# A change to a kernel

A Trainium2 kernel in Tile. Each change is traced through the code before it is run; then its result is given, and at the end why.

## The inputs

The reference program's inputs, by name, type and shape:

~~~text
L0_attn_x: float32 [8, 1024, 256]
L0_attn_Mq: float32 [256, 512]
L0_attn_Mk: float32 [256, 512]
L0_attn_Mv: float32 [256, 256]
L0_ffn_w_gate: float32 [704, 256]
L0_ffn_w_up: float32 [704, 256]
L0_ffn_w_down: float32 [256, 704]
L1_attn_w_qkv: float32 [256, 768]
L1_attn_b_qkv: float32 [768]
L1_attn_g_q: float32 [16]
L1_attn_be_q: float32 [16]
L1_attn_g_k: float32 [16]
L1_attn_be_k: float32 [16]
L1_attn_w_proj: float32 [256, 256]
L1_attn_b_proj: float32 [256]
L1_ffn_W: float32 [256, 256]
L1_ffn_b: float32 [256]
L1_ffn_R: float32 [8, 256]
L1_ffn_A: float32 [8, 16, 256]
L1_ffn_B: float32 [8, 256, 16]
~~~

## The kernel

This version passes the check below. Parts that the changes do not touch are left out, as marked.

~~~python
from contextlib import ExitStack
import concourse.bass as bass
import concourse.tile as tile
from concourse import mybir
from concourse.masks import make_identity
from concourse._compat import with_exitstack
F32 = mybir.dt.float32
F32R = mybir.dt.float32r
I32 = mybir.dt.int32
AF = mybir.ActivationFunctionType
ALU = mybir.AluOpType
AX = mybir.AxisListType
PSUM = bass.MemoryType.PSUM
DRAM = bass.MemoryType.DRAM
P = 128
TERMS = ((0, 0), (0, 1), (1, 0))
@with_exitstack
def transformer_kernel(
# ... lines 19 to 26 left out
    w_down: bass.AP,
# ... lines 28 to 41 left out
):
    nc = tc.nc
    B, C, D = x_in.shape
    NT = C // P
    KD = D // P
    H0, K0 = 8, 64
    V0 = D // H0
    NPR = H0 // 2
    LAG = 2
    FF = w_gate.shape[0]
    BLK = 16
    HALF = FF // 2
    FROW = [(i * P, min(P, FF - i * P)) for i in range((FF + P - 1) // P)]
    FCH = []
    for n, w in ((4, 118), (2, 116)):
        for _ in range(n):
            FCH.append((FCH[-1][0] + FCH[-1][1] if FCH else 0, w))
    assert sum(FCH[-1]) == FF
    NF = len(FCH)
    H1, HD = 16, 16
    NG, HG = 4, 4
    VW = HD + 1
    E = ffn_rT.shape[1]
    ER = ffn_aT.shape[1]
    RK = ER // E
    ATT0 = B * NT * H0
    BEGIN = ATT0 - 56
    ATT1 = ATT0 + 14
    XT_BUFS = 2
    WEIGHTS = 0
    const = ctx.enter_context(tc.tile_pool(name="const", bufs=1))
    dram = ctx.enter_context(tc.tile_pool(name="dram", bufs=1, space=DRAM))
    work = ctx.enter_context(tc.tile_pool(name="work", bufs=2))
    ps_acc = ctx.enter_context(tc.tile_pool(name="ps_acc", bufs=1, space=PSUM))
    ps_one = ctx.enter_context(tc.tile_pool(name="ps_one", bufs=3, space=PSUM))
    def psum_acc(name):
        return ps_acc.tile([P, 512], F32, tag="acc", name=name)
    def psum_one(name):
        return ps_one.tile([P, 512], F32, tag="m", name=name)
    def psum_m(name):
        if ps_m is None:
# ... lines 83 to 88 left out
        return work.tile([P, 512], F32R, tag=f"w{i}", name=name, bufs=1)
    def pair_tile(tag, name, bufs=2, dt=F32):
# ... lines 91 to 93 left out
        return work.tile([P, 1024], F32R, tag="pack", name=name, bufs=9)
# ... lines 95 to 97 left out
        return work.tile([P, 2, 512], F32, tag="ex", name=name, bufs=4)
    x2d = dram.tile([B, C, D], F32, name="x2d")
# ... lines 100 to 105 left out
    def split(hi, lo, src):
        nc.scalar.copy(hi, src)
        nc.vector.tensor_tensor(lo, src, f32(hi), ALU.subtract)
    def split_full(hi, lo, src, name, engine=None):
        shape = list(src.shape)
        n = 1
        for d in shape[1:]:
            n *= d
        full = work.tile([P, 512], F32, tag="full", name=name)[: shape[0], :n]
        if len(shape) == 3:
            full = full.rearrange("p (a b) -> p a b", a=shape[1])
        nc.scalar.copy(full, src)
        nc.vector.tensor_copy(hi, full)
        (engine or nc.gpsimd).tensor_tensor(lo, full, f32(hi), ALU.subtract)
    def layernorm_stats(x, name):
        stats = work.tile([P, 2, 6], F32, tag="ln_stats", name=f"st_{name}", bufs=4)
        mv_ = work.tile([P, 2, 2], F32, tag="ln_mv", name=f"mv_{name}", bufs=4)
        rstd = work.tile([P, 2], F32, tag="ln_rstd", name=f"rs_{name}", bufs=4)
        for i in range(2):
            nc.vector.bn_stats(stats[:, i, :], x[:, i, :])
            nc.vector.bn_aggr(mv_[:, i, :], stats[:, i, :])
# ... lines 127 to 131 left out
    def all_of(gen):
        while True:
            try:
                next(gen)
            except StopIteration as end:
                return end.value
    def layernorm_pool(dst, src, mv_, rstd):
        nc.gpsimd.tensor_tensor(mv_[:, :, 0], mv_[:, :, 0], rstd, ALU.mult)
        nc.gpsimd.tensor_scalar(mv_[:, :, 0], mv_[:, :, 0], -1.0, 0.0, ALU.mult, ALU.add)
        for i in range(2):
            nc.gpsimd.tensor_scalar(
                dst[:, i, :], src[:, i, :], rstd[:, i : i + 1], mv_[:, i, 0:1], ALU.mult, ALU.add
            )
    def layernorm_vector(dst, src, mv_, rstd):
# ... lines 146 to 150 left out
    class Fp4:
        def __init__(self, pool, src, n, rows, name, kind, twice=False):
            self.pool, self.n, self.rows, self.name, self.kind = pool, n, rows, name, kind
            self.src, self.nb, self.two = src, n // BLK, 2.0 if twice else 1.0
            self.S = src[:rows, :n]
        def blocks(self, t):
            return t.rearrange("p (b k) -> p b k", k=BLK)
        def spread(self, t):
            return t.unsqueeze(2).to_broadcast([self.rows, self.nb, BLK])
        def scale(self):
            def small(tag):
                t = self.pool.tile(
                    [P, FF // BLK], F32, tag=f"q_{tag}", name=f"q_{tag}_{self.name}", bufs=3
                )
                return t[: self.rows, : self.nb]
# ... lines 166 to 179 left out
        def binade(self):
# ... lines 181 to 183 left out
            m = m[: self.rows, : self.n]
# ... lines 185 to 193 left out
    def layer0(ff, ps_two):
        def psum_s(name):
            return ps_two.tile([P, 2, 512], F32, tag="s", name=name)
        NQ = B * NT // 2
# ... lines 198 to 200 left out
        ks_d, qh_d, ql_d = scratch("ks_d"), scratch("qh_d"), scratch("ql_d")
        def constant_rows():
            t = work.tile([P, 2, 256], F32, tag="bias1", name="rows", bufs=1)
            for i, (d, val) in enumerate(((q_d, 0.0), (k_d, 1.0))):
# ... lines 205 to 210 stand in the diff
                            ),
                            in_=t[:, i, :].unsqueeze(1).to_broadcast([P, C // 256, 256]),
                        )
        class Load:
            def __init__(self, src, nm, scale, slot):
# ... lines 216 to 220 left out
                for i in range(2):
                    tiles = [
# ... lines 223 to 225 left out
                    self.parts.append(
                        [tiles[c * n // 512][:, c * n % 512 :][:, :n] for c in range(KD)]
                    )
            def middle(self, c):
                if c:
                    return
                for c in range(KD):
                    hi, lo = self.parts[0][c], self.parts[1][c]
                    nc.scalar.activation(hi, self.raw[:, c], AF.Copy, scale=self.scale)
                    nc.vector.scalar_tensor_tensor(
                        lo, self.raw[:, c], self.scale, f32(hi), ALU.mult, ALU.subtract
                    )
        def pair_rows(t, q):
            return t[q // QB].rearrange("(n p) d -> p n d", p=P)[
                :, q % QB * 2 : q % QB * 2 + 2, :
            ]
        xnT, vals = {}, {}
# ... lines 243 to 248 stand in the diff
                    v = value_tile(f"v0_{q // QB}")[:, : NT * D]
                    vals[q // QB] = v.rearrange("p (n d) -> p n d", n=NT)
            def middle(self, c):
                q = self.q
                if c == 0:
# ... lines 254 to 268 stand in the diff
                q = self.q
                if c == 9:
                    self.pt = psum_m(f"lnT_{q}").rearrange("p (c t) -> p c t", c=KD)
                    for i in range(2):
                        for c in range(KD):
                            nc.tensor.transpose(
                                self.pt[:, c, i * P : (i + 1) * P],
# ... lines 276 to 282 stand in the diff
                        n = 0
                        for k in range(KD):
                            for l, r in TERMS:
# ... lines 286 to 294 left out
        class Project:
            def __init__(self, q, loads):
                self.q, self.loads = q, loads
            def early(self, c):
                q = self.q
# ... lines 300 to 306 stand in the diff
                    self.store([(qh_d, 0, 0), (qh_d, 1, 0), (ql_d, 0, 1), (ql_d, 1, 1)])
                if c in (self.loads, self.loads + 4):
                    self.load((c - self.loads) // 4)
            def late(self, c):
                if c in (0, 2, 8, 10):
# ... lines 312 to 320 left out
                    pp = psum_m(f"p{nm}0_{self.q}_{p2}")
                    self.pp = pp.rearrange("p (r t) -> p r t", r=2)
                    for i in range(2):
                        n = 0
                        for c in range(KD):
                            for l, r in TERMS:
                                nc.tensor.matmul(
                                    self.pp[:, i, :],
# ... lines 329 to 340 left out
            def load(self, i):
                blk = 2 * self.q + i
                got = []
                for d, nm in ((ks_d, "ks"), (qh_d, "qh"), (ql_d, "ql")):
# ... lines 345 to 351 left out
                    got.append(t)
                packs[blk] = got
        res, oTs = {}, {}
        class Attend:
# ... lines 356 to 362 left out
            def scores(self, j):
                ks, qh, ql = packs[self.blk]
                s = self.s[j] = psum_s(f"s0_{self.blk}_{j}")
                for half in range(2):
                    for i, q in enumerate((qh, ql)):
                        nc.tensor.matmul(
                            s[:, half, :],
                            ks[:, j, :],
                            q[:, half * 4 : half * 4 + 4, :],
                            start=(i == 0),
                            stop=(i == 1),
                        )
# ... lines 375 to 384 left out
            def values(self, j):
                nm = f"{self.blk}_{j}"
                z = self.z.pop(j)
                vz = work.tile([P, D], F32, tag="vz", name=f"vz_{nm}", bufs=3)
# ... lines 389 to 404 left out
            def early(self, c):
                q, i = divmod(self.blk, 2)
# ... lines 407 to 410 left out
                elif c == 12 and i:
                    nc.vector.tensor_tensor(res[q], res[q], self.pt, ALU.add)
            def late(self, c):
                q, i = divmod(self.blk, 2)
# ... lines 415 to 420 left out
        GU = [(i, min(256, FF - i)) for i in range(0, FF, 256)]
        wgu_w = [ff.tile([P, KD, 2 * FF], F32R, name=f"wgu_{i}") for i in range(2)]
        wd_w = [ff.tile([P, NF, D], F32R, name=f"wd_{i}") for i in range(2)]
# ... lines 424 to 430 left out
        def split_ff(parts, got, name):
            f0, n, w, ptv = got
            split_full(
# ... lines 434 to 436 left out
        class Weight:
            def __init__(self, nm, tiles, rows):
                self.nm, self.tiles, self.rows = nm, tiles, rows
                n = tiles[0][0].shape[1]
                self.down = n == FF
                self.n = n * len(tiles)
                self.raw = ff.tile([P, FF], F32, tag="h", name=nm, bufs=2)
                for i, (src, r0, _) in enumerate(tiles):
                    nc.sync.dma_start(
                        out=self.raw[:rows, i * n : (i + 1) * n], in_=src[r0 : r0 + rows, :]
                    )
                self.q = Fp4(ff, self.raw, self.n, rows, nm, "h")
            def middle(self, c):
                if c < 5:
                    (self.q.scale, self.q.normalise, self.q.binade, self.q.round, self.q.restore)[
# ... lines 452 to 458 stand in the diff
                            split_ff(
                                [w[:, :, c0 : c0 + P] for w in wd_w], pt, f"wdf_{self.nm}_{i}"
                            )
                        return
                    for i, (_, _, c0) in enumerate(self.tiles):
                        cols = slice(c0, c0 + self.rows)
                        split(
                            wgu_w[0][:, :, cols], wgu_w[1][:, :, cols],
# ... lines 467 to 473 stand in the diff
                    self.pt = psum_m(f"{self.nm}T").rearrange("p (i c n) -> p i c n", i=2, c=KD)
                    for i in range(2):
                        for c in range(KD):
                            nc.tensor.transpose(
                                self.pt[:, i, c, : self.rows],
                                self.raw[: self.rows, i * D + c * P : i * D + (c + 1) * P],
                                ident[: self.rows, : self.rows],
                            )
        xq = {}
        class Quantise:
            def __init__(self, q):
                self.q = q
            def middle(self, c):
                q = self.q
                if c == 0:
                    stats = all_of(layernorm_stats(res[q], f"f0_{q}"))
                    self.xn = ff.tile([P, 2 * D], F32, tag="xn2", name=f"xn2_{q}")
                    layernorm_pool(
                        self.xn.rearrange("p (i d) -> p i d", i=2), res[q], *stats
                    )
                    self.f = Fp4(ff, self.xn, 2 * D, P, f"x_{q}", "x")
                elif c == 2:
                    self.f.scale()
                elif c == 4:
                    self.f.normalise()
                elif c == 5:
                    self.f.binade()
                elif c == 6:
                    self.f.round()
                elif c == 7:
                    self.f.restore()
            def early(self, c):
                q = self.q
                if c == 10:
# ... lines 508 to 511 left out
                    split_full(
# ... lines 513 to 515 left out
            def late(self, c):
                if c == 9:
                    self.pt = psum_m(f"xqT_{self.q}")
                    for i in range(2 * KD):
                        cols = slice(i * P, (i + 1) * P)
                        nc.tensor.transpose(self.pt[:, cols], self.xn[:, cols], ident)
        class FeedForward:
            def __init__(self, t):
                self.t = t
            def early(self, c):
                t = self.t
                if 1 <= c <= 3:
                    if c == 1:
                        self.h = ff.tile([P, FF], F32, tag="h", name=f"h_{t}", bufs=2)
                    f0, w = GU[c - 1]
                    hc, gate, up = self.h[:, f0 : f0 + w], self.gu[:, :w], self.gu[:, w : 2 * w]
                    nc.scalar.activation(hc, gate, AF.Tanh, scale=0.5)
                    nc.vector.scalar_tensor_tensor(hc, hc, 1.0, gate, ALU.add, ALU.mult)
                    nc.vector.tensor_tensor(hc, hc, up, ALU.mult)
                elif c == 13:
# ... lines 536 to 540 left out
                elif c == 14:
                    split_ff(self.hT, self.pt, f"hTf_{t}_1")
                elif c == 16:
                    q, i = divmod(t, 2)
# ... lines 545 to 547 left out
            def middle(self, c):
                if c == 4:
                    self.f = Fp4(ff, self.h, FF, P, f"h_{self.t}", "h", twice=True)
                    self.f.scale()
                elif c == 5:
                    self.f.normalise()
                elif c == 7:
                    self.f.binade()
                elif c == 8:
                    self.f.round()
                elif c == 9:
                    self.f.restore()
            def late(self, c):
# ... lines 561 to 577 left out
                if c in (14, 15):
                    if c == 14:
                        self.po = psum_m(f"po_f0_{t}")[:, :D]
# ... lines 581 to 592 left out
        first.append(Prepare(1))
        loaded.append(Load(mv, "mv", 1.0, 8))
        mk_w, mq_w, mv_w = (w.parts for w in loaded)
        jobs = []
# ... lines 597 to 629 stand in the diff
                    getattr(w, part)(n - start)
        n = min(x[0] for x in jobs)
        while jobs or live:
            while jobs and jobs[0][0] <= n:
                _, start, stages, make = jobs.pop(0)
                live.append((start, stages, make()))
            blk, j = divmod(n, H0)
            a = None
            if 0 <= n < NS:
                if j == 0:
                    a = Attend(blk)
                    att[blk] = a
                    live.append((n, 13, a))
                a = att[blk]
                a.scores(j)
            if a:
                a.largest(j)
            stage("early")
            yield 3 * n
            if 0 < n <= NS:
                pb, pj = divmod(n - 1, H0)
                att[pb].invert(pj)
            stage("middle")
            yield 3 * n + 1
            if a:
                a.exponentials(j)
            if 0 < n <= NS:
                pb, pj = divmod(n - 1, H0)
                att[pb].values(pj)
            stage("late")
            yield 3 * n + 2
            if 2 <= n < NS + 2:
# ... lines 662 to 669 stand in the diff
        QH = C // 2
        T2 = 2 * P
        NQ = NT // 2
        NH = 2 * H1
        STEPS = B * NG * 16
        yield
        k = BEGIN - ATT1
        psum_s = psum_one
        def busy():
            return k < ATT0 - ATT1 or 0 <= k < STEPS
        def side():
            return nc.gpsimd if busy() else nc.vector
        def after(steps, place, columns=0):
            return steps, place, columns
        free = {"xld": 2, "xn": 1, "xT": XT_BUFS, "qk": 2}
        def take(what):
            while not free[what]:
                yield after(1, "middle")
# ... lines 688 to 690 left out
        bias = work.tile([P, 3 * D], F32, name="bias1", bufs=1)
# ... lines 692 to 710 left out
        def load_weight(i):
            src = (*(w_qkv[:, u * D : (u + 1) * D] for u in range(3)), w_proj, ffn_bT)[i]
            n = src.shape[0] // P
            raw = raw_tile(i, f"w1raw_{i}")[:, : n * D]
            rawv = raw.rearrange("p (c n) -> p c n", c=n)
            nc.sync.dma_start(out=rawv, in_=src.rearrange("(c p) n -> p c n", p=P))
            yield after(6 + i % 2, "middle")
            if i < 2:
                for c in range(n):
                    centre(rawv[:, c], f"{i}_{c}")
                    yield after(2, "middle")
            hi, lo = (w[:, :n] for w in weights[i])
            nc.scalar.copy(hi, rawv)
            nc.gpsimd.tensor_tensor(lo, rawv, f32(hi), ALU.subtract)
        def load_bias():
            nc.sync.dma_start(out=bias, in_=b_qkv.unsqueeze(0).to_broadcast([P, 3 * D]))
            for i, src in enumerate((g_q, be_q, g_k, be_k)):
# ... lines 728 to 731 left out
            yield after(2, "middle")
            for i in range(2):
                yield after(2, "middle")
                centre(bias[:, i * D : (i + 1) * D], f"bias_{i}")
            nc.vector.tensor_scalar(gb[:, 0:2], gb[:, 0:2], float(HD) ** -0.5, None, ALU.mult)
        def values_tile():
            v = value_tile(f"v_aug{len(v_aug)}").rearrange("p (t n) -> p t n", t=NT)
            v_aug.append(v)
# ... lines 740 to 744 left out
        def load_late():
            n = D + ER + E
            parts = [late.tile([P, KD, n], F32R, name=f"w_far_{i}", bufs=1) for i in range(2)]
            bias2 = late.tile([P, 2, D], F32, name="bias2", bufs=1)
            for i, src in enumerate((b_proj, ffn_b)):
                nc.sync.dma_start(out=bias2[:, i, :], in_=src.unsqueeze(0).to_broadcast([P, D]))
            order = late.tile([P, E], F32, name="order", bufs=1)
# ... lines 752 to 754 left out
            for c in range(KD):
# ... lines 756 to 763 left out
                yield after(3, "middle")
                nc.scalar.copy(parts[0][:, c], raw)
                nc.gpsimd.tensor_tensor(parts[1][:, c], raw, f32(parts[0][:, c]), ALU.subtract)
        def matmul3(dst, lhs, rhs, start=True, stop=True):
            n = len(lhs[0])
            for c in range(n):
                for k, (l, r) in enumerate(TERMS):
# ... lines 771 to 787 left out
        def rsqrt(y, s, n, name):
# ... lines 789 to 794 left out
            for _ in range(3):
                yield after(1, "middle")
# ... lines 797 to 801 left out
        def full_tile(name):
            if late is None:
                return work.tile([P, 512], F32, tag="full", name=name)
            return late.tile([P, 512], F32, tag="full1", name=name, bufs=4)
        def split_any(hi, lo, src, name):
            if not busy():
                return split(hi, lo, src)
# ... lines 809 to 811 left out
            nc.scalar.copy(hi, src)
            nc.scalar.copy(full, src)
            nc.gpsimd.tensor_tensor(lo, full, f32(hi), ALU.subtract)
# ... lines 815 to 824 left out
        def spread_stats(x, name):
            gen = layernorm_stats(x, name)
            next(gen)
            yield after(1, "middle")
            return all_of(gen)
        def layernorm(dst, x, stats):
            (layernorm_pool if busy() else layernorm_vector)(dst, x, *stats)
        prepared = [0] * B
        def prepare(b, p):
            nm = f"{b}_{p}"
            yield from take("xld")
            x = pair_tile("xld", f"xld1_{nm}")
# ... lines 837 to 839 left out
            yield after(6, "middle")
            stats = yield from spread_stats(x, f"a1_{nm}")
            yield after(1, "middle")
            yield from take("xn")
            xn = pair_tile("xn", f"xn_a1_{nm}", bufs=1)
            layernorm(xn, x, stats)
            yield from take("xT")
            yield after(1, "middle")
            give("xld")
            yield after(1, "tensor", 1024)
            pt = transposed(xn, f"lnT_a1_{nm}")
            give("xn")
            yield after(1, "early")
            xT = [pair_tile(f"xT{i}", f"xT{i}_a1_{nm}", XT_BUFS, F32R) for i in range(2)]
            split_any(*xT, pt, f"xTf_a1_{nm}")
# ... lines 855 to 858 left out
            for i in range(2):
                lhs = cut(xT, slice(i * P, (i + 1) * P))
                for j in range(3):
                    po = psum_m(f"pqkv_{nm}_{i}_{j}")[:, :D]
# ... lines 863 to 898 left out
            give("xT")
            yield after(0, "middle")
            rstd = work.tile([P, 2 * NH], F32, tag="qk_r", name=f"qk_r_{nm}")
            yield from rsqrt(rstd, sums, 2 * NH, nm)
            for i in range(2):
                if i:
                    yield after(1, "middle")
# ... lines 906 to 912 left out
            for s in range(2):
# ... lines 914 to 916 left out
                pt = transposed(qk[:, :, s * D : (s + 1) * D], f"pqkT_{nm}_{s}")
# ... lines 918 to 928 left out
                hi, lo = (
# ... lines 930 to 932 left out
                nc.scalar.copy(hi, full)
                side().tensor_tensor(lo, full, f32(hi), ALU.subtract)
                d = (q_d, k_d)[s][b % 2]
                for term, pair in enumerate(TERMS):
                    nc.sync.dma_start(
# ... lines 938 to 940 left out
                        in_=f32(lo if pair[s] else hi),
                    )
            prepared[b] += 1
        groups = [(b, g) for b in range(B) for g in range(NG)]
        packs = {}
        def load_group(n):
# ... lines 947 to 949 left out
            for p in (2 * g, 2 * g + 1):
                pack = []
                for d, nm in ((q_d, "qp"), (k_d, "kp")):
# ... lines 953 to 957 left out
                    pack.append(t)
                packs[n].append(pack)
        class Largest:
            def __init__(self, n, half):
                self.n, self.half = n, half
                self.mx = work.tile([P, 2, 4, HG], F32, tag="mx1", name=f"mx1_{n}_{half}")
            def scores(self, j, f):
                i, t = divmod(j, 4)
                q, k = packs[self.n][i]
                tok = (self.half * 4 + t) * P
                pms = []
                for e in range(2):
                    r = slice(e * 64, (e + 1) * 64)
                    pm = psum_m(f"m1_{self.n}_{self.half}_{j}_{e}_{f}")
                    nc.tensor.matmul(
                        pm, q[r, tok : tok + P], k[r, f * 512 : (f + 1) * 512],
                        start=True, stop=True,
                    )
                    pms.append(pm)
                for e, pm in enumerate(pms):
                    h = 2 * i + e
                    nc.vector.tensor_reduce(
                        self.mx[:, f, t, h : h + 1], pm, AX.X, ALU.max, negate=True
                    )
            def rows(self):
                nm = f"{self.n}_{self.half}"
                mx = self.mx
                nc.vector.tensor_tensor(mx[:, 0], mx[:, 0], mx[:, 1], ALU.min)
                mr = work.tile([P, 4, HG, 2], F32R, tag="mr1", name=f"mr1_{nm}")
                nc.vector.tensor_copy(mr[:, :, :, 0], mx[:, 0])
                nc.vector.tensor_tensor(
                    mr[:, :, :, 1], mx[:, 0], f32(mr[:, :, :, 0]), ALU.subtract
                )
                yield after(1, "tensor", 1024)
                pt = psum_m(f"pm1_{nm}")[: 2 * HG, :]
                for i in range(4):
                    nc.tensor.transpose(
                        pt[:, i * P : (i + 1) * P],
                        f32(mr[:, i]).rearrange("p h r -> p (h r)"),
                        ident,
                    )
                yield after(1, "early")
                rows = work.tile([P, 512], F32R, tag="oT", name=f"mrows_{nm}")[: 2 * HG]
                nc.scalar.copy(rows, pt)
                for i in range(2):
                    q = packs[self.n][i][0]
                    nc.sync.dma_start(
                        out=f32(q[35:84:16, self.half * QH : (self.half + 1) * QH]),
                        in_=f32(rows[4 * i : 4 * i + 4, :]),
                    )
        outs = {}
        def out_tiles(b, half):
            nm = f"o1_{b}_{half}"
            if b:
                return [late.tile([P, 4, D], F32, tag="o1", name=nm, bufs=3)]
            if half:
                return [work.tile([P, 4, D], F32, tag="o1", name=nm, bufs=1)]
            return [pair_tile("x", f"{nm}_{i}", 4) for i in range(2)]
        class Attend:
            def __init__(self, n, half):
                self.n, self.half = n, half
                self.b, self.g = groups[n]
                self.s, self.ex = {}, {}
            def scores(self, t, i):
                q, k = packs[self.n][i]
                s = self.s[i] = [
                    psum_s(f"s1_{self.n}_{self.half}_{t}_{i}_{e}") for e in range(2)
                ]
                for e in range(2):
                    r = slice(e * 64, (e + 1) * 64)
                    nc.tensor.matmul(
                        s[e],
                        k[r, t * P : (t + 1) * P],
                        q[r, self.half * QH : (self.half + 1) * QH],
                        start=True,
                        stop=True,
                    )
            def exponential(self, t, i, e):
                if e == 0:
                    self.ex[t, i] = ex_tile(f"ex1_{self.n}_{self.half}_{t}_{i}")
                nc.scalar.activation(self.ex[t, i][:, e, :], self.s[i][e], AF.Exp)
            def values(self, t):
                if t == 0:
                    self.pav = psum_acc(f"pav_{self.n}_{self.half}")
# ... lines 1042 to 1053 left out
            def finish(self):
                nm = f"{self.n}_{self.half}"
# ... lines 1056 to 1064 left out
                if self.g == 0:
                    outs[self.b, self.half] = out_tiles(self.b, self.half)
# ... lines 1067 to 1069 left out
                o, cols = outs[self.b, self.half], slice(self.g * W, (self.g + 1) * W)
# ... lines 1071 to 1078 left out
        class Finish:
            def __init__(self, b, half):
                self.b, self.half = b, half
                self.nm = f"{b}_{half}"
                self.x = []
                for i in range(2):
                    x = pair_tile("x", f"x1_{self.nm}_{i}", 4)
                    nc.sync.dma_start(out=x, in_=self.rows(x2d, i))
                    self.x.append(x)
                self.gh = late.tile([P, 4, ER + E], F32, tag="gh", name=f"gh_{self.nm}")
                self.G = self.gh[:, :, ER:]
                self.done = 0
            def rows(self, t, i):
                n = self.half * 4 + 2 * i
                return t[self.b].rearrange("(n p) d -> p n d", p=P)[:, n : n + 2, :]
            def project(self, i):
                nm, x = f"{self.nm}_{i}", self.x[i]
                bias2, far = late_weights["bias"], late_weights["far"]
                def add_bias(j):
                    nc.gpsimd.tensor_tensor(
                        x, x, bias2[:, j, :].unsqueeze(1).to_broadcast([P, 2, D]), ALU.add
                    )
                yield after(0, "tensor", 1024)
                o = outs[self.b, self.half]
# ... lines 1103 to 1105 left out
                yield after(1, "early")
                oT = [
                    late.tile([P, KD, T2], F32R, tag=f"oTT{u}", name=f"oTT{u}_{nm}")
                    for u in range(2)
                ]
                split_any(*oT, pt, f"oTTf_{nm}")
                yield after(2, "tensor", 1536)
                for t in range(2):
                    po = psum_m(f"po1_{nm}_{t}")[:, :D]
                    matmul3(po, cut(oT, slice(t * P, (t + 1) * P)), cut(wproj, slice(0, D)))
                    yield after(1, "early")
                    add_from(x[:, t, :], po, f"po1s_{nm}_{t}")
                    if t == 0:
                        yield after(0, "tensor", 1536)
                yield after(1, "middle")
                stats = yield from spread_stats(x, f"f1_{nm}")
                yield after(1, "middle")
                xn = late.tile([P, 2, D], F32, tag="xn1", name=f"xn_f1_{nm}")
                layernorm(xn, x, stats)
                add_bias(1)
                yield after(2, "tensor", 1024)
                pt = transposed(xn, f"lnT_f1_{nm}")
                yield after(1, "early")
                xT = [
                    late.tile([P, KD, T2], F32R, tag=f"xTf{u}", name=f"xTf{u}_{nm}")
                    for u in range(2)
                ]
                split_any(*xT, pt, f"xTf_f1_{nm}")
                for t in range(2):
                    yield after(3 if t == 0 else 0, "tensor", 2400)
                    po = psum_m(f"far_{nm}_{t}")[:, : D + ER + E]
                    matmul3(
                        po, cut(xT, slice(t * P, (t + 1) * P)), cut(far, slice(0, D + ER + E))
                    )
                    yield after(1, "early")
                    nc.scalar.copy(self.gh[:, 2 * i + t, :], po[:, D:])
                    add_from(x[:, t, :], po[:, :D], f"far_s_{nm}_{t}")
# ... lines 1143 to 1147 left out
            def gates(self):
                nm, G, order = self.nm, self.G, late_weights["order"]
                shape = [P, 4, E]
                def col(tag):
                    return late.tile([P, 4], F32, tag=f"g_{tag}", name=f"g_{tag}_{nm}")
                def row(tag):
                    return late.tile(shape, F32, tag=f"g_{tag}", name=f"g_{tag}_{nm}")
# ... lines 1155 to 1161 left out
                yield after(1, "middle")
# ... lines 1163 to 1171 left out
                k1, k2, rest = row("k1"), row("k2"), row("rest")
                first_largest(k1, G)
                nc.vector.scalar_tensor_tensor(rest, k1, -2.0, G, ALU.mult, ALU.add)
                yield after(1, "middle")
                first_largest(k2, rest)
                nc.vector.tensor_tensor(k1, k1, k2, ALU.add)
                nc.vector.tensor_tensor(G, G, k1, ALU.mult)
                yield after(1, "middle")
# ... lines 1180 to 1183 left out
            def feed_forward(self):
                nm = self.nm
                gh = self.gh[:, :, :ER].rearrange("p t (e r) -> p t e r", e=E)
                yield after(0, "middle")
# ... lines 1188 to 1201 left out
                ghT = [
                    late.tile([P, 1, QH], F32R, tag=f"ghT{u}", name=f"ghT{u}_{nm}", bufs=1)
# ... lines 1204 to 1206 left out
                for i in range(2):
                    yield after(2 if i == 0 else 0, "tensor", 1536)
                    po = psum_m(f"po_f1_{nm}_{i}").rearrange("p (t d) -> p t d", t=2)
                    for t in range(2):
                        tok = (2 * i + t) * P
                        matmul3(
                            po[:, t, :], cut(ghT, slice(tok, tok + P)), cut(w_b, slice(0, D))
                        )
                    yield after(1, "early")
                    add_from(self.x[i], po, f"po_f1s_{nm}_{i}")
                    nc.sync.dma_start(out=self.rows(out, i), in_=self.x[i])
        LEAD = 11
        live = []
        room = 0
        def go(entry):
            try:
                steps, place, columns = next(entry[4])
                entry[1:4] = k + steps, place, columns
            except StopIteration:
                live.remove(entry)
        def begin(job, rank):
            entry = [rank, k, "", 0, job]
            live.append(entry)
            live.sort(key=lambda e: e[0])
            go(entry)
            return entry
        def run(place):
            nonlocal room
            for entry in list(live):
                while entry in live and entry[2] == place and entry[1] <= k:
                    if place == "tensor":
                        if room <= 0:
                            return
                        room -= entry[3]
                    go(entry)
        jobs = [(k, load_bias)]
        for i in range(5):
            jobs.append((k + 4 * (i // 2), lambda i=i: load_weight(i)))
        jobs.append((40, load_late))
        jobs.sort(key=lambda x: x[0])
        prepares = []
        for b in range(B):
            for p in range(NQ):
                start = 64 * b - 79 + 10 * p if b else k + (0, 4, 13, 17)[p]
                prepares.append((start, b, p))
        finishes = [(64 * b + 58 + 8 * half, b, half) for b in range(B) for half in range(2)]
        posts = []
        loads = list(range(len(groups)))
        attends, largests = {}, {}
        values_tile()
        while k < STEPS + LEAD or live or finishes:
            if ps_m is not None and len(v_aug) == 1:
                values_tile()
            while jobs and jobs[0][0] <= k:
                begin(jobs.pop(0)[1](), 0)
            while prepares and prepares[0][0] <= k:
                _, b, p = prepares.pop(0)
                begin(prepare(b, p), 1)
            posts = [e for e in posts if e in live]
            if finishes and finishes[0][0] <= k and len(posts) < 2:
                _, b, half = finishes.pop(0)
                f = Finish(b, half)
                for i in range(2):
                    posts.append(begin(f.project(i), 2))
            n = loads[0] if loads else None
            if loads and k >= 16 * n - (16 if n % NG else 14 if n else 12):
                load_group(loads.pop(0))
            at = la = None
            if 0 <= k < STEPS:
                u, t = divmod(k, 8)
                if t == 0:
                    attends[u] = Attend(*divmod(u, 2))
                at = attends[u]
                at.scores(t, 0)
            if 0 <= k + LEAD < STEPS:
                u, j = divmod(k + LEAD, 8)
                if j == 0:
                    largests[u] = Largest(*divmod(u, 2))
                la = largests[u]
                la.scores(j, 0)
            if at:
                at.exponential(t, 0, 0)
            run("early")
            if late is None:
                yield
            if at:
                at.exponential(t, 0, 1)
            if 0 < k <= STEPS:
                u, tb = divmod(k - 1, 8)
                attends[u].values(tb)
                if tb == NT - 1:
                    begin(attends[u].finish(), 0)
            if at:
                at.scores(t, 1)
            if la:
                la.scores(j, 1)
            if at:
                at.exponential(t, 1, 0)
                at.exponential(t, 1, 1)
            run("middle")
            if late is None:
                yield
            if la and j == 7:
                begin(la.rows(), 0)
            if ps_m is None:
                room = 1
            else:
                room = min(room, 0) + (4000 if not at else 1200 if late is None else 2200)
            run("tensor")
            k += 1
            yield
    engines = {nc.tensor.engine, nc.vector.engine, nc.scalar.engine, nc.gpsimd.engine}
    with tc.manual_schedule(engines=engines), ExitStack() as ps, ExitStack() as sb:
        def pool(stack, name, bufs, **kwargs):
            return stack.enter_context(tc.tile_pool(name=name, bufs=bufs, **kwargs))
        ps_m = late = None
        second = layer1()
        next(second)
        for n in layer0(pool(sb, "ff0", 1), pool(ps, "ps_two", 2, space=PSUM)):
            if n == 3 * (ATT0 + 2):
                ps.close()
                ps_m = pool(ps, "ps_m", 4, space=PSUM)
            if n >= 3 * BEGIN:
                next(second)
        sb.close()
        late = pool(sb, "late1", 2)
        for _ in second:
# ... lines 1334 to 1338 left out
):
# ... lines 1340 to 1344 left out
    ins = {
        "x": L0_attn_x, "mq": L0_attn_Mq, "mk": L0_attn_Mk, "mv": L0_attn_Mv,
        "w_gate": L0_ffn_w_gate, "w_up": L0_ffn_w_up, "w_down": L0_ffn_w_down,
# ... lines 1348 to 1355 left out
    arrays, args = {}, []
    for name, a in ins.items():
        a = np.ascontiguousarray(a)
        arrays[f"in_{name}_dram"] = a
        args.append(
            nc.dram_tensor(
# ... lines 1362 to 1365 left out
    args.append(nc.dram_tensor("out_0_dram", shape, F32, kind="ExternalOutput").ap())
    with tile.TileContext(nc) as tc:
        transformer_kernel(tc, *args)
    r = run_bass_kernel_spmd(nc, [arrays], core_ids=[0])
    return r.results[0]["out_0_dram"]
~~~

## The check

Each version is built for the chip and then run in the instruction-level simulator with its race detector on. The run must end, and the outputs must be finite and agree with the reference within bounds. A version can fail by a data race, a semaphore race, a deadlock, NaN or inf, wrong values, a read of memory that it has not written, or a refusal by the build. The simulator fills memory that was never written with NaN and refuses most reads of bytes that still belong to an earlier tile. Tile gives a tile its slot at its first write; tiles of one tag take their slots in the order in which the code first writes them, while other ready work may be reordered; a deadlock over slots is found when the kernel is built. The race detector takes semaphore waits and drains, with what follows from them, as order. Queue order serves between TensorE's matmuls and transposes, except in the row-tile case below; on another engine it does not order a compute instruction's write after an earlier compute instruction's read, whatever the distance. It also counts as data races, when nothing orders them, two engines on one PSUM bank and 32-partition quadrant, reads included; two matmuls from different row tiles of one tiling mode into one bank and quadrant; and two Pool instructions in which different Q7 cores both read or both write the same 16 partitions, the cores being counted from each operand's start partition. A wait on an engine's compute instruction covers its earlier compute instructions. Most reads of SBUF or PSUM bytes last written under another tensor's name are refused, padding included.

## Change 1, to the kernel above

~~~diff
--- before.py
+++ after.py
@@ -205,6 +205,7 @@
                 nc.vector.memset(t[:, i, :], val)
                 for u in range(2):
                     for h in range(0, H1, 8):
+                        yield
                         nc.sync.dma_start(
                             out=d[u][h : h + 8, :, 3, :].rearrange(
                                 "h d (a t) -> (h d) a t", t=256
@@ -243,6 +244,7 @@
         class Prepare:
             def __init__(self, q):
                 self.q = q
+                self.values = 19 if q >= 4 else 11
                 self.x = pair_tile("xld", f"xld_{q}")
                 nc.sync.dma_start(out=self.x, in_=pair_rows(x_in, q))
                 if q % QB == 0:
@@ -254,15 +256,17 @@
                     self.stats = all_of(layernorm_stats(self.x, f"a0_{q}"))
                 elif c == 1:
                     self.xn = pair_tile("xn", f"xn_{q}", bufs=1)
-                    layernorm_pool(self.xn, self.x, *self.stats)
+                    (layernorm_vector if q < 2 else layernorm_pool)(self.xn, self.x, *self.stats)
             def early(self, c):
                 q = self.q
                 if c == 10:
                     xT = xnT[q] = [
                         pair_tile(f"xT{i}", f"xT{i}_{q}", XT_BUFS, F32R) for i in range(2)
                     ]
-                    split_full(xT[0], xT[1], self.pt, f"xTf_{q}")
-                elif c == 20:
+                    split_full(
+                        xT[0], xT[1], self.pt, f"xTf_{q}", nc.gpsimd if q else nc.vector
+                    )
+                elif c == self.values + 1:
                     t = q % QB * 2
                     nc.scalar.copy(vals[q // QB][:, t : t + 2, :], self.pv)
             def late(self, c):
@@ -276,7 +280,7 @@
                                 self.xn[:, i, c * P : (c + 1) * P],
                                 ident,
                             )
-                elif c == 19:
+                elif c == self.values:
                     self.pv = psum_m(f"pv0_{q}").rearrange("p (t d) -> p t d", t=2)
                     for i in range(2):
                         toks = slice(i * P, (i + 1) * P)
@@ -300,7 +304,7 @@
                 if c in (1, 3, 9, 11):
                     p2 = 2 if c in (3, 11) else 0
                     hi, lo = (t[:, p2 : p2 + 2, :] for t in self.parts)
-                    split_full(hi, lo, self.pp, f"ppf_{q}_{c}")
+                    split_full(hi, lo, self.pp, f"ppf_{q}_{c}", nc.gpsimd if q >= 5 else nc.vector)
                 if c == 3:
                     self.store([(ks_d, 0, 0), (ks_d, 1, 1)])
                 elif c == 11:
@@ -452,7 +456,7 @@
                         c
                     ]()
             def early(self, c):
-                if c == 6:
+                if c == 7:
                     if self.down:
                         c0 = self.tiles[0][2]
                         for i, pt in enumerate(self.pt):
@@ -467,7 +471,7 @@
                             self.pt[:, i, :, : self.rows],
                         )
             def late(self, c):
-                if c == 5:
+                if c == 6:
                     if self.down:
                         self.pt = [transpose_ff(self.raw, f"{self.nm}T", i) for i in range(2)]
                         return
@@ -597,33 +601,33 @@
         def job(start, stages, make, ahead=0):
             jobs.append((start - ahead, start, stages, make))
         for q in range(NQ):
-            start = (q - 4) * 16 - 14 if q >= 4 else (-39, -38, -27, -22)[q]
+            start = (q - 4) * 16 - 14 if q >= 6 else (-39, -38, -28, -17, -5, 6)[q]
             job(start, 21, lambda q=q: first[q] if q < 2 else Prepare(q), ahead=8)
-            loads = (q - 2) * 16 + 24
-            start = loads - 44 if q >= 3 else (-28, -23, -15)[q]
+            loads = (q - 2) * 16 + 24 if q else -17
+            start = loads - 44 if q >= 4 else (-29, -18, -6, 4)[q]
             job(start, loads - start + 5, lambda q=q, c=loads - start: Project(q, c))
             job((q + 1) * 16 + 4, 11, lambda q=q: Quantise(q))
             for i in range(2):
                 t = 2 * q + i
                 job((q + 2) * 16 + 8 * i + 1, 17, lambda t=t: FeedForward(t))
         for i, w in enumerate(loaded):
-            job(-37 + i, 2, lambda w=w: w)
-        rows = []
+            job((-38, -37, -36)[i], 2, lambda w=w: w)
+        tiles = []
         for f0, w in GU:
             gate, up = ([], [])
             for src, got, c0 in ((w_gate, gate, 2 * f0), (w_up, up, 2 * f0 + w)):
                 for r in range(0, w, P):
                     got.append((src, f0 + r, c0 + r))
             if w % 256:
-                rows += [([a, b], min(P, FF - a[1])) for a, b in zip(gate, up)]
+                tiles += [([a, b], min(P, FF - a[1])) for a, b in zip(gate, up)]
             else:
-                rows += [(gate, P), (up, P)]
-        rows += [([(w_down, i * P, i * P)], P) for i in range(D // P)]
-        for i, args in enumerate(rows):
-            job(WEIGHTS + 4 * i, 8, lambda a=args, i=i: Weight(f"wf{i}", *a), ahead=2)
+                tiles += [(gate, P), (up, P)]
+        tiles += [([(w_down, i * P, i * P)], P) for i in range(D // P)]
+        for i, args in enumerate(tiles):
+            job(WEIGHTS + 5 * i, 9, lambda a=args, i=i: Weight(f"wf{i}", *a), ahead=2)
         jobs.sort(key=lambda x: x[0])
         NS = B * NT * H0
-        live, att = [], {}
+        live, att, rows = [], {}, constant_rows()
         def stage(part):
             for start, _, w in sorted(live, key=lambda x: not isinstance(x[2], Project)):
                 if n >= start and hasattr(w, part):
@@ -662,8 +666,8 @@
                 pb, pj = divmod(n - 2, H0)
                 att[pb].add_values(pj)
             live = [x for x in live if n - x[0] < x[1] - 1]
-            if n == 9:
-                constant_rows()
+            if n >= 48 and n % 4 == 0:
+                next(rows, None)
             n += 1
     def layer1():
         W = HG * HD
~~~

### Trace

1. Hunks, in order.
- `constant_rows` gains a `yield` before each DMA. It touches tile `rows` (tag `bias1`, one slot) and row 3 of `q_d`/`k_d`.
- `Prepare` gets `self.values`, and a vector layernorm for q < 2. It touches tags `xld` and `xn`.
- The xT split takes vector for q = 0, and the value copy follows `self.values + 1`.
- The value matmul moves to c == `self.values`, touching a `psum_m` tile.
- The Project split runs on vector for q < 5.
- `Weight.early` moves from 6 to 7 and `Weight.late` from 5 to 6. These touch `raw` (pool `ff`, tag `h`, two slots), PSUM, `wgu_w` and `wd_w`.
- The job table changes: Prepare, Project and Load starts, weights every 5 steps instead of 4 with length 9, and list `rows` renamed `tiles`.
- `rows` becomes the generator, advanced from n = 48 on multiples of 4.

2. Generator. There are 2·2·2 = 8 yields, so nine `next` calls finish it: n = 48, 52, ..., 80. The call at 48 does the memset of i = 0. Those at 52, 56 and 60 issue one DMA each. The one at 64 issues the fourth DMA and the second memset, and 68 to 80 issue the last four. `next(rows, None)` tolerates exhaustion. The list that held weight rows is now `tiles`, and `enumerate(tiles)` matches, so no name clashes.

3. Does the late generator collide with `bias1` of the second layer? That tile is first written by `load_bias` at n = BEGIN. C = 1024, since `(self.half * 4 + t) * P` spans two halves, so NT = 8. For B = 2, BEGIN = 128 - 56 = 72, and the bias DMA is traced before the rows DMAs of 72, 76 and 80. If the tag is shared, bias waits for rows to be released. The remaining rows DMAs need only the memset of n = 64 and go out on sync, which is not in `engines`; being ready, they may pass the bias DMA. A larger B puts BEGIN beyond 80. No cycle shows here.

4. Value timing. For q = 0, Prepare starts at -39: xT is split at -29, the value matmul runs late at -28, and the copy is early at -27. xT is written before its matmul. For q = 4 and 5 the starts are -5 and 6 with values at 19, hence n = 14 and 25, after the splits at 5 and 16. Project(0) starts at -29 with `late(0)`, after the early split of the same step.

Engine choice: the Project and q = 0 xT splits subtract from `full`, an SBUF copy, with `hi` also in SBUF, which is legal on vector or Pool. `layernorm_vector` is partly left out but existed before.

5. Weights: how many, and when? FF = 4·118 + 2·116 = 704, so GU is (0,256), (256,256), (512,192). The first two give two entries each. The last has 192 % 256 nonzero, and the zip over r = 0, 128 gives two more, which makes six. With D = 256 (`H1, HD = 16, 16`), w_down adds two: wf6 and wf7. Weight i starts at 5i, is made at 5i - 2, runs `middle` at c = 0..4, transposes from `self.raw` late at 5i + 6, and is copied out early at 5i + 7.

6. Are wgu halves ready for the first FeedForward? Job t = 0 starts at (0+2)·16 + 1 = 33. wf5 starts at 25 and its split is early at 32. The first gate/up matmuls can be no earlier than late 33, so that is in time. The wd halves come at early 37 and 42, before `self.po` at late c = 14, n = 47.

7. Now tag `h`, which has `bufs=2`. Its users are `self.raw = ff.tile([P, FF], F32, tag="h", name=nm, bufs=2)` and, in FeedForward, `self.h = ff.tile([P, FF], F32, tag="h", ..., bufs=2)`.
- First trips: wf0 is made as its job comes up at -2, with transposes at 6. wf1 is made at 3, with transposes at 11. wf2 is made at 8, after wf0's last read at 6. Those fit.
- Later: wf5 is made at 23, last read at 31. wf6 is made at 28, last read late at 36. wf7 is made at 33, takes wf5's slot, and is last read at 41.
- h_0: `early` with c == 1 is n = 34, and its first write is `nc.scalar.activation(hc, gate, AF.Tanh, scale=0.5)`.

At n = 34 both slots are held, by wf6 and wf7. The third tile in first-write order, h_0, needs the slot of wf6, whose last reader is `transpose_ff(self.raw, ...)` at late 36.

8. Can wf6 finish while the Tanh waits? All four compute engines are in `tc.manual_schedule(engines=engines)`, so their instruction order is the code's order. ScalarE stands at the Tanh of n = 34. Everything behind it on ScalarE stands too, including `a.exponentials(34)`, written after the early stage.

On TensorE the transposes of wf6 come after `a.scores(j)` for n = 35 and 36. `psum_s` draws from `ps_two` with 2 buffers. Steps 34 and 35 hold both, and the score tile of 36 needs that of 34, which its exponentials still have to read. The exponentials body is left out, but its place after the Tanh and its read of the scores follow from its name and from `self.s[j]`.

There is a second path. wf6's `middle(4)`, `restore`, is at n = 34 behind `nc.vector.scalar_tensor_tensor(hc, hc, 1.0, gate, ...)`, which needs the Tanh output, if restore uses VectorE; its engine is not shown. The first path does not need this one.

9. Is the old spacing different in fact? There wf6 started at 24 and transposed at 29. wf7 started at 28, was made at 26 and transposed late at 33. Both raw tiles were free one step before n = 34, so h_0 found a slot. The new spacing moves wf6's last read to 36 and wf7's to 41, past h_0's first write. Only the sync DMA may be reordered, and first writes within a tag keep code order, so wf7 keeps its place ahead of h_0. Even if h_0 took the slot before wf7, no printed rule would permit that exchange.

10. Weighing. The cycle is: Tanh h_0 (ScalarE, n = 34) → release of wf6 raw → transposes of wf6 (TensorE, n = 36) → scores 36 → release of scores 34 → exponentials 34 (ScalarE, behind the Tanh). It depends on fixed queue orders and slot counts, not on timing, and stands on every schedule. The build would meet it while allocating slots. The `bias1` overlap in step 3 closes as far as printed. The forecast is a deadlock over tag `h`, found at build.

Verdict before the run: it deadlocks (chance of passing: 4 in 100).

### Result

The version deadlocked.

~~~text
DeadlockException: Deadlock detected!
Tile x_4_3128 (needed by I-3129, InstDMACopy from kernel.py::365) is waiting for a slot of tag 'x' of pool 'work' (bufs=4); all of that tag's slots are held by x_0_522, x_1_1135, x_2_1743, x_3_2436.
Tile xld_9_2863 (needed by I-2864, InstDMACopy from kernel.py::249) is waiting for a slot of tag 'xld' of pool 'work' (bufs=2); all of that tag's slots are held by xld_7_1511, xld_8_2163.
Tile ks_7_2256 (needed by I-2257, InstDMACopy from kernel.py::350) is waiting for a slot of tag 'pack' of pool 'work' (bufs=9); all of that tag's slots are held by ks_4_1445, ks_5_1589, ks_6_2098, qh_4_1447, qh_5_1591, qh_6_2100, ql_4_1449, ql_5_1593, ql_6_2102.
Tile h_0_1813 (needed by I-1814, InstActivation from kernel.py::536) is waiting for a slot of tag 'h' of pool 'ff0' (bufs=2); all of that tag's slots are held by wf6_1580, wf7_1773.
Tile gu_0_2_1882 (needed by I-1883, InstMatmult from kernel.py::572) is waiting for a slot of tag 'm' of pool 'ps_one' (bufs=3); all of that tag's slots are held by gu_0_0_1790, gu_0_1_1833, pt0_1_1877.
If the tiles on a line above must be live at the same time, raise bufs= for their tag or give some of them another tag.
  line 1371, in kernel: with tile.TileContext(nc) as tc:
~~~

## Trying a fix

Steps 7 and 10 found it: the `h_0` line names `wf6` and `wf7` as holders of tag `h`. The repair must put `wf6`'s transposes before step 34. `WEIGHTS = -3` does so and keeps the new spacing; spacing 4 would put a fourth `m` tile at step 14.

~~~diff
--- before.py
+++ after.py
@@ -69,5 +69,5 @@
     ATT1 = ATT0 + 14
     XT_BUFS = 2
-    WEIGHTS = 0
+    WEIGHTS = -3
     const = ctx.enter_context(tc.tile_pool(name="const", bufs=1))
     dram = ctx.enter_context(tc.tile_pool(name="dram", bufs=1, space=DRAM))
~~~

Weight i is made at 5i - 5 and last read late at 5i + 3, so `wf6` ends at 33, before `h_0` at early 34; `wf7` ends at 38, before `h_1` at 42. The risk is tag `m`: late 33 holds two `wf6` tiles and `gu_0_0`, late 38 two `wf7` tiles and one of Project(5), each exactly three. Left-out PSUM users could still upset that count, but a pass is likely. Chance of passing: 86 in 100.

The patched version passed the check.

The run bears out that moving the weights three steps earlier ends the stall; it was not run on a chip. The patch cures the fault and keeps the spacing of 5. It gives up three steps of delay before the weights' work begins. The forecast's three `m` tiles at late 33 and 38 guess that `transpose_ff`, left out, takes one each. The try's "must" is too strong: a third `h` slot might serve without moving `wf6`, but neither it nor its space was tested.

## Why change 1 failed

The deciding rule is that tiles of one tag get their slots in first-write order, under an engine order fixed by `manual_schedule`: a last read that stands later in the code than the write waiting for its slot can close a cycle. It comes from the stated check and the code. In the passing kernel the spacing was 4 and the transpose at c == 5, so the last reads, at 29 and 33, came before that write.

On a chip. The build stops while the instructions are being ordered, so no program exists and nothing reaches a chip.

The trace in hindsight. The forecast was right, with the right root, and step 7 decided it. Steps 8 and 10 close the cycle through "scores 36", which TensorE does not reach: the message shows it stopped one step earlier, at gu_0_2, for a slot of tag `m`. One holder of that tag is gu_0_0, by its name the tile that the waiting Tanh reads. Step 8's exponentials rested on a left-out body, and the message does not need them. Step 3 left `bias1` open for B = 2. The message's xld_9 needs NQ of at least 10, hence B of at least 3 with NT = 8, so BEGIN is at least 136 and the rows end at 80; that doubt closes. The patched version passed with the spacing and the transpose step of the change kept.

To carry over. When producers that share a slot tag with a later consumer are spaced further apart or read later, recompute each tile's last-read step against the consumer's first-write step. Under a fixed engine order, also look at which queue stops before the releasing read.
